# A change to a kernel

A Trainium2 kernel in raw Bass. Each change is traced through the code before it is run; then its result is given, and at the end why.

## The inputs

From the reference program:

~~~python
kernel_name = 'mk_decoder_preln_d1_seqx_r4_f5f559'
~~~

The reference program's inputs, by name, type and shape:

~~~text
x: float32 [4, 512, 512]
ctx_2048: float32 [4, 512, 512]
L0_attn_Wq: float32 [512, 2048]
L0_attn_bq: float32 [2048]
L0_attn_Wk: float32 [512, 2048]
L0_attn_bk: float32 [2048]
L0_attn_Wv: float32 [512, 2048]
L0_attn_bv: float32 [2048]
L0_attn_Wo: float32 [2048, 512]
L0_attn_bo: float32 [512]
L0_xattn_gamma: float32 []
L0_ffn_w1: float32 [1365, 512]
L0_ffn_w3: float32 [1365, 512]
L0_ffn_w2: float32 [512, 1365]
~~~

## The kernel

This version passes the check below. Parts that the changes do not touch are left out, as marked.

~~~python
from collections import namedtuple
from contextlib import ExitStack
import concourse.bass as bass
from concourse import mybir
F32 = mybir.dt.float32
F32R = mybir.dt.float32r
I32 = mybir.dt.int32
ACT = mybir.ActivationFunctionType
ALU = mybir.AluOpType
AX = mybir.AxisListType.X
P = 128
B, T, C = 4, 512, 512
CK = C // P
TJ = T // P
# ... lines 15 to 22 left out
HID = int(2 * C * 4 / 3)
HC = -(-HID // P)
HP = HC * P
# ... lines 26 to 86 left out
def decoder_block(nc, x, ctx, wk, wq, wo, wvt, bk, bq, bv_col, bo, gamma, w1t, w3t, w2t, out):
    x1_dram = nc.dram_tensor("x1_scratch", [B, T, C], F32, kind="Internal").ap()
    stat_dram = nc.dram_tensor("stat_scratch", [B, T, 2], F32, kind="Internal").ap()
# ... lines 90 to 94 left out
    with stack:
# ... lines 96 to 98 left out
        for name in (
# ... lines 100 to 107 left out
            "x1d_in0", "x1d_in1", "kd_in0", "kd_in1", "vd_in", "gam_in", "w_in", "w2_in", "x2_in", "x2_kept", "r_half", "u0_ready", "u1_ready", "u0_free", "u1_free", "gh2", "gl2", "y_ready", "st_in", "xq", "qh", "ql", "kh", "kl", "vth",
            "s_ready", "s_free", "t_ready", "t_free", "r_ready", "r_free",
            "xmx", "xrinv", "xpn", "pxh", "x3n", "x3h", "link_b",
# ... lines 111 to 113 left out
        ident = stack.enter_context(nc.sbuf_tensor("ident", [P, P], F32))
# ... lines 115 to 126 left out
        bank = [stack.enter_context(nc.psum_tensor(f"bank{i}", [P, 512], F32)) for i in range(8)]
        CREDIT = {"dve": ("y", "u0_free", "u1_free"), "pool": ("gl2",), "sp": ("y_out",)}
# ... lines 129 to 150 left out
        KB = 1024
# ... lines 152 to 185 left out
        w13 = put("w13", 0, [P, 2, CK, HID], F32R)
        vd, th = put("vd", 43 * KB, [P, C]), put("th", 45 * KB, [P, T])
# ... lines 188 to 194 left out
        x3h, x3l = put("x3h", 112 * KB, [P, CK, T], F32R), put("x3l", 120 * KB, [P, CK, T], F32R)
        kl = put("kl", 128 * KB, [P, 2, C], F32R)
        uu, gf = put("uu", 132 * KB, [P, T]), put("gf", 134 * KB, [P, T])
        gth, gtl = put("gth", 136 * KB, [P, HC, T], F32R), put("gtl", 158 * KB, [P, HC, T], F32R)
        w2 = put("w2", 180 * KB, [P, HC, C], F32R)
        mem.close()
        u_bank, y_bank = bank[5:7], [bank[7], bank[5]]
        main = Mem(x1d=x1d, kd=kd, vd=vd, qst=qst, kh=kh, kl=kl, vts=vts, pe_x=pe_x, pxh=pxh, pxl=pxl, x2=x2,
                   s=bank[0:2], t=bank[2:4], r=bank[4], ring=2)
# ... lines 204 to 237 left out
        U_PIECES = 2 * HC
# ... lines 239 to 243 left out
        def t_x3(b, t):
            return b * T_TILES + (V_TILES + 4 * XH + t)
# ... lines 246 to 251 left out
        def x3_bank(b, t):
            return bank[4 + t % 2] if b == 0 else main.t[t_x3(0, t) % 2]
# ... lines 254 to 259 left out
        def sp_head(sp, m, b, h):
# ... lines 261 to 268 left out
            for half in range(2):
                part = slice(XD * half, XD * (half + 1))
# ... lines 271 to 297 left out
        def sp_w2(sp):
            sp.wait_ge(s["out_ready"], PASSES * GROUPS * PB * HG)
            for b in range(B - PB, B):
                sp.wait_ge(s[f"x1_out{b}"], 16)
            full = HC - 1
            sp.dma_start(w2[:, 0:full, :].bitcast(F32), wq_dram[2][0:full * P, :].rearrange("(c p) n -> p c n", p=P)).then_inc(s["w2_in"], 16)
            sp.dma_start(w2[0:chunk_rows(full), full, :].bitcast(F32), wq_dram[2][full * P:HID, :]).then_inc(s["w2_in"], 16)
        def sp_w13(sp, w):
            if w == 0:
                sp.wait_ge(s["a_ready"], A["M", PASSES - 1, GROUPS - 1, CK - 1, PB - 1] + 1)
                for v in range(3):
                    sp.wait_ge(s[f"w_stored{v}"], 16 * (TERNARY // 3))
            else:
                sp.wait_ge(s["wal_pool"], wal_pool(PASSES, 0))
                sp.wait_ge(s["wbl"], CK * load(PASSES, 0))
            sp.dma_start(w13[:, w].bitcast(F32), wq_dram[w].rearrange("(c p) n -> p c n", p=P)).then_inc(s["w_in"], 16)
        def stage_b_sp(sp):
            p = PASSES - 1
            sp_w13(sp, 1)
            sp_x2_back(sp)
            sp.wait_ge(s["a_ready"], A["R", p, GROUPS - 1, CK - 1, 1] + 1)
            sp_stats(sp, 1)
            sp_head(sp, main, 1, 0)
            sp_head(sp, main, 1, 1)
            sp_x1_data(sp, p, 0)
            sp_x1_stat(sp, p, 0)
            sp_x1_data(sp, p, 1)
            sp_head(sp, main, 1, 2)
            sp_w2(sp)
            sp_x1_stat(sp, p, 1)
            sp.wait_ge(s["x2_kept"], TJ)
            sp.dma_start(main.x2[:], x1_dram[1].rearrange("(t p) c -> p t c", p=P)).then_inc(s["x2_in"], 16)
            for h in range(3, XH):
                sp_head(sp, main, 1, h)
            for b in range(2, B):
                sp_rows(sp, b, b - 2)
            sp_rows(sp, None, B - 2)
            sp_rows(sp, None, B - 1)
            sp.wait_ge(s["y_out"], 1 + 16 * TJ * B)
            sp.wait_ge(s["gate_dve"], B)
            sp.wait_ge(s["gate_pool"], B * S_TILES)
            sp.wait_ge(s["gate_sp"], 1)
        def pe_vt(pe, m, b, h):
            pe.wait_ge(s["vd_in"], b * 16 * V_TILES + 16 * (h // 2 + 1))
            pe_wait(pe, "t_free", t_v(b, h), m.ring)
            tb = m.t[t_v(0, h) % 2]
            for c in range(CK):
                mm = pe.transpose(tb[:, c * P:(c + 1) * P], m.vd[:, c * P:(c + 1) * P], ident[:])
            mm.then_inc(s["t_ready"], 1)
        def pe_wait(pe, free, index, ring):
            if index >= ring:
                pe.wait_ge(s[free], index - (ring - 1))
        def pe_pt(pe, m, b, h, q):
            pe.wait_ge(s["xpn"], b * S_TILES + (4 * h + q + 1))
            pe_wait(pe, "t_free", t_p(b, h, q), m.ring)
            tb = m.t[t_p(0, h, q) % 2]
            for c in range(CK):
                mm = pe.transpose(tb[:, c * P:(c + 1) * P], m.pe_x[:, q, c * P:(c + 1) * P], ident[:])
            mm.then_inc(s["t_ready"], 1)
        def pe_sx(pe, m, b, h, q):
            if q == 0:
                pe.wait_ge(s["ql"], b * XH + (h + 1))
                pe.wait_ge(s["kl"], b * XH + (h + 1))
            pe_wait(pe, "s_free", b * S_TILES + (4 * h + q), m.ring)
            lhs = m.qst[:, h % 2, q * P:(q + 1) * P]
            pe.matmul(m.s[q % 2][:], lhs, m.kh[:, h % 2, :], start=True, stop=False)
            pe.matmul(m.s[q % 2][:], lhs, m.kl[:, h % 2, :], start=False, stop=True).then_inc(s["s_ready"], 1)
        def pe_ret(pe, m, b, h, half):
            n = b * XH + h
            pe.wait_ge(s["t_free"], t_p(b, h, 2 * half + 1) + 1)
            if half == 0:
                pe_wait(pe, "r_free", n, 1)
            cols = slice(2 * P * half, 2 * P * (half + 1))
            for c in range(CK):
                lhs = m.vts[:, h % 4, c, :]
                pe.matmul(m.r[:, cols], lhs, m.pxh[:, c, cols], start=c == 0, stop=False)
                mm = pe.matmul(m.r[:, cols], lhs, m.pxl[:, c, cols], start=False, stop=c == CK - 1)
            mm.then_inc(s["r_ready"], 1)
        def pe_up(pe, f, piece):
            i, w = piece // 2, piece % 2
            m = chunk_rows(i)
# ... lines 379 to 405 stand in the diff
            tb = x3_bank(b, t)
            for c in range(CK):
                mm = pe.transpose(tb[:, c * P:(c + 1) * P], pe_x[:, t, c * P:(c + 1) * P], ident[:])
            mm.then_inc(s["t_ready"], 1)
        def pe_turn(pe, b, f, nxt):
            for h in range(XH):
# ... lines 412 to 418 stand in the diff
                        if q == 1 and h >= 2:
                            pe_ret(pe, main, b, h - 2, 1)
                        if q == 3 and h >= 1:
                            pe_ret(pe, main, b, h - 1, 0)
# ... lines 423 to 442 stand in the diff
            if f is not None:
                pe_down(pe, f, TJ - 1)
            if b is not None:
                for t in range(2, TJ):
                    pe_x3(pe, b, t)
        def stage_b_pe(pe):
            turns(lambda b, f, nxt: pe_turn(pe, b, f, nxt))
        def act_prep(act, m, b, h):
            n, slot = b * XH + h, h % 2
            act.wait_ge(s[f"kd_in{slot}"], b * 128 + 32 * (h // 2 + 1))
            if h >= 2 or b > 0:
                act.wait_ge(s["s_ready"], b * S_TILES + 4 * (h - 1))
            act.activation(m.kh[:, slot, :], m.kd[:, slot, :], ACT.Copy).then_inc(s["kh"], 1)
            act.wait_ge(s["xq"], n + 1)
            act.activation(m.qst[:, slot, :], m.x1d[:, slot, :], ACT.Copy).then_inc(s["qh"], 1)
        def v_tile(m, h):
            tb = m.t[t_v(0, h) % 2][:].rearrange("p (c e n) -> p e c n", e=2, n=XD)
            return tb, m.vts[:, h % 4:h % 4 + 2, :, 0:XD], m.vts[:, h % 4:h % 4 + 2, :, XD:P]
        def act_vt(act, m, b, h):
            tb, high, low = v_tile(m, h)
            act.wait_ge(s["t_ready"], t_v(b, h) + 1)
            act.activation(high, tb, ACT.Copy).then_inc(s["vth"], 1)
        def act_px(act, m, b, h, q):
            tb = m.t[t_p(0, h, q) % 2][:].rearrange("p (c n) -> p c n", n=P)
            act.wait_ge(s["t_ready"], t_p(b, h, q) + 1)
            act.activation(m.pxh[:, :, q * P:(q + 1) * P], tb, ACT.Copy).then_inc(s["pxh"], 1)
        def act_exp(act, m, b, h, q):
            act.wait_ge(s["xmx"], b * S_TILES + (4 * h + q + 1))
            act.activation(m.pe_x[:, q, :], m.s[q % 2][:], ACT.Exp, bias=xmx[:, q:q + 1],
                           accum_out=xrs[:, q:q + 1]).then_inc(s["s_free"], 1)
        def act_tanh(act, f, piece):
            i, w = piece // 2, piece % 2
            m = chunk_rows(i)
            n = f * HC + i
            if w == 0:
                act.wait_ge(s["u0_ready"], n + 1)
                act.wait_ge(s["u0_free"], 1 + n)
                act.activation(th[0:m, :], u_bank[0][0:m, :], ACT.Tanh, scale=wthr[0:m, 0, 0:1]).then_inc(s["tanh"], 1)
        def act_gate(act, f, piece):
            i, w = piece // 2, piece % 2
            m = chunk_rows(i)
            if w:
                act.wait_ge(s["u1_free"], 1 + f * HC + i + 1)
                act.activation(gth[0:m, i, :], gf[0:m, :], ACT.Copy).then_inc(s["gh2"], 1)
        def act_keep(act, f, t):
            act.wait_ge(s["x3n"], (f + 1) * TJ)
            act.wait_ge(s["y_out"], 1 + f * (16 * TJ))
            act.activation(x2res[:, t, :], x2[:, t, :], ACT.Copy).then_inc(s["x2_kept"], 1)
        def act_x3(act, b, t):
            tb = x3_bank(b, t)[:].rearrange("p (c n) -> p c n", n=P)
            act.wait_ge(s["t_ready"], t_x3(b, t) + 1)
            act.activation(x3h[:, :, t * P:(t + 1) * P], tb, ACT.Copy).then_inc(s["x3h"], 1)
        def act_turn(act, b, f, nxt):
            for n in range(S_TILES):
                h, q = n // 4, n % 4
                if f is not None:
# ... lines 499 to 509 stand in the diff
                    if n < TJ:
                        act_keep(act, f, n)
                    for piece in pieces(n - GATE_LAG):
                        act_gate(act, f, piece)
            if f is not None:
                for n in range(S_TILES, S_TILES + GATE_LAG):
                    for piece in pieces(n - TANH_LAG):
                        act_tanh(act, f, piece)
                    for piece in pieces(n - GATE_LAG):
                        act_gate(act, f, piece)
            if b is not None:
                for q in range(4):
                    act_px(act, main, b, XH - 1, q)
                if nxt is not None:
                    act_prep(act, main, nxt, 0)
                for t in range(TJ):
                    act_x3(act, b, t)
        def stage_b_act(act):
            turns(lambda b, f, nxt: act_turn(act, b, f, nxt))
        def dve_q(dve, m, b, h):
            n, slot = b * XH + h, h % 2
            dve.wait_ge(s[f"x1d_in{slot}"], b * 128 + 32 * (h // 2 + 1))
            if h == 0:
                dve.wait_ge(s["st_in"], b * 32 + 32)
            dve.tensor_scalar(m.x1d[:, slot, :], m.x1d[:, slot, :], stx[:, h, 0:1], stx[:, h, 1:2],
                              ALU.subtract, ALU.mult).then_inc(s["xq"], 1)
        def dve_vt(dve, m, b, h):
            tb, high, low = v_tile(m, h)
            dve.wait_ge(s["vth"], b * V_TILES + (h // 2 + 1))
            dve.tensor_tensor(low, tb, high.bitcast(F32), ALU.subtract).then_inc(s["t_free"], 1)
        def dve_px(dve, m, b, h, q):
            tb = m.t[t_p(0, h, q) % 2][:].rearrange("p (c n) -> p c n", n=P)
            dve.wait_ge(s["pxh"], b * S_TILES + (4 * h + q + 1))
            dve.tensor_tensor(m.pxl[:, :, q * P:(q + 1) * P], tb, m.pxh[:, :, q * P:(q + 1) * P].bitcast(F32),
                              ALU.subtract).then_inc(s["t_free"], 1)
        def dve_max(dve, m, b, h, q):
            dve.wait_ge(s["s_ready"], b * S_TILES + (4 * h + q + 1))
            dve.reduce_max(xmx[:, q:q + 1], m.s[q % 2][:], axis=AX, negate=True).then_inc(s["xmx"], 1)
        def dve_rinv(dve, m, b, h, q):
            dve.wait_ge(s["s_free"], b * S_TILES + (4 * h + q + 1))
            dve.reciprocal(xri[:, q:q + 1], xrs[:, q:q + 1]).then_inc(s["xrinv"], 1)
        def dve_ret(dve, m, b, h):
            n = b * XH + h
            rows_ = slice(XD * (h % 2), XD * (h % 2) + XD)
            dve.wait_ge(s["r_ready"], 2 * n + 2)
            dst = m.x2[rows_, h // 2, :]
            if h == 0:
                dve.wait_ge(s["x2_in"], b * 16 + 16)
            dve.tensor_tensor(dst, dst, m.r[0:XD, :], ALU.add).then_inc(s["r_half"], 1)
            dve.wait_ge(s["r_half"], n + 1)
            dve.tensor_tensor(dst, dst, m.r[XD:P, :], ALU.add).then_inc(s["r_free"], 1)
        def dve_moments(dve, m, b, t):
            dve.wait_ge(s["r_free"], b * XH + 2 * (t + 1))
            dve.bn_stats(bst_b[:, t, :], m.x2[:, t, :])
        def dve_up(dve, f, piece):
            i, w = piece // 2, piece % 2
            m = chunk_rows(i)
            n = f * HC + i
            if w == 0:
                dve.wait_ge(s["tanh"], n + 1)
                dve.wait_ge(s["u1_free"], 1 + n)
                dve.scalar_tensor_tensor(uu[0:m, :], th[0:m, :], 1.0, u_bank[0][0:m, :], ALU.add, ALU.mult).then_inc(s["u0_free"], 1)
            else:
                dve.wait_ge(s["u1_ready"], n + 1)
                dve.wait_ge(s["u0_free"], 1 + n + 1)
                dve.wait_ge(s["gl2"], 1 + n)
                dve.scalar_tensor_tensor(gf[0:m, :], uu[0:m, :], wscale[0:m, 0:1], u_bank[1][0:m, :], ALU.mult, ALU.mult).then_inc(s["u1_free"], 1)
        def dve_y(dve, f, t):
            dve.wait_ge(s["y_ready"], f * TJ + (t + 1))
            if t == 0:
                dve.wait_ge(s["x2_kept"], f * TJ + TJ)
            dve.scalar_tensor_tensor(x2res[:, t, :], y_bank[t % 2][:], wmean[:, 2:3], x2res[:, t, :],
                                     ALU.mult, ALU.add).then_inc(s["y"], 1)
        def dve_moments_back(dve, t):
            dve.wait_ge(s["x2_back"], 16)
            dve.bn_stats(bst_b[:, t, :], x2[:, t, :])
        def dve_x3(dve, b, count):
            def link(ins):
                count[0] += 1
                ins.then_inc(s["link_b"], 1)
                dve.wait_ge(s["link_b"], b * LINK_B + count[0])
            dve.wait_ge(s["r_free"], b * XH + XH)
            i = dve.bn_stats(bst_b[:, TJ - 1, :], x2[:, TJ - 1, :])
            link(i)
            gate(dve, "dve")
            for t in range(TJ):
                i = dve.bn_aggr(mv_b[:, t, :], bst_b[:, t, :])
            link(i)
            link(dve.tensor_copy(nvar_b[:], mv_b[:, :, 1]))
            newton_rsqrt(dve, link, rstd_b[:], ntmp_b[:], nvar_b[:])
            assert count[0] == LINK_B, count
        def dve_x3n(dve, b, t):
            dve.wait_ge(s["t_ready"], t_x3(b, 0))
            dve.tensor_scalar(pe_x[:, t, :], x2[:, t, :], mv_b[:, t, 0:1], rstd_b[:, t:t + 1], ALU.subtract, ALU.mult).then_inc(s["x3n"], 1)
        def dve_x3l(dve, b, t):
            tb = x3_bank(b, t)[:].rearrange("p (c n) -> p c n", n=P)
            dve.wait_ge(s["x3h"], b * TJ + (t + 1))
            dve.tensor_tensor(x3l[:, :, t * P:(t + 1) * P], tb, x3h[:, :, t * P:(t + 1) * P].bitcast(F32),
                              ALU.subtract).then_inc(s["t_free"], 1)
        def dve_turn(dve, b, f, nxt, between=None):
            for n in range(S_TILES):
                h, q = n // 4, n % 4
                if b is not None:
# ... lines 613 to 619 stand in the diff
                        dve_up(dve, f, piece)
                if b is not None:
                    if h:
# ... lines 623 to 631 stand in the diff
            if f is not None:
                for n in range(S_TILES, S_TILES + TANH_LAG):
                    for piece in pieces(n - TANH_LAG):
                        dve_up(dve, f, piece)
            if b is not None:
                dve_rinv(dve, main, b, XH - 1, 3)
                dve_px(dve, main, b, XH - 1, 0)
                dve_ret(dve, main, b, XH - 2)
                dve_px(dve, main, b, XH - 1, 1)
                dve_px(dve, main, b, XH - 1, 2)
                dve_moments(dve, main, b, TJ - 2)
                if nxt is not None:
                    dve_q(dve, main, nxt, 0)
            if f is not None:
                dve_y(dve, f, 0)
            if b is not None:
                dve_px(dve, main, b, XH - 1, 3)
                dve_ret(dve, main, b, XH - 1)
                dve_x3(dve, b, [0])
                for t in range(TJ):
                    dve_x3n(dve, b, t)
            if f is not None:
                for t in range(1, TJ - 1):
                    dve_y(dve, f, t)
            if b is not None:
                dve_x3l(dve, b, 0)
                dve_x3l(dve, b, 1)
            if f is not None:
                dve_y(dve, f, TJ - 1)
            if b is not None:
                for t in range(2, TJ):
                    dve_x3l(dve, b, t)
        def stage_b_dve(dve, link):
            def attention_rest(n):
                if n < 4:
                    dve_x1(dve, link, PASSES - 1, 1, n)
            turns(lambda b, f, nxt: dve_turn(dve, b, f, nxt, attention_rest if f == 0 else None))
        def pool_prep(pool, m, b, h):
            n, slot = b * XH + h, h % 2
            pool.wait_ge(s["kh"], n + 1)
            pool.tensor_tensor(m.kl[:, slot, :], m.kd[:, slot, :], m.kh[:, slot, :].bitcast(F32), ALU.subtract).then_inc(s["kl"], 1)
            pool.wait_ge(s["qh"], n + 1)
            pool.wait_ge(s["kl"], n + 1)
            pool.tensor_tensor(m.qst[XD:P, slot, :], m.x1d[XD:P, slot, :], m.qst[XD:P, slot, :].bitcast(F32), ALU.subtract).then_inc(s["ql"], 1)
            pool.wait_ge(s["ql"], n + 1)
        def pool_prob(pool, m, b, h, q):
            pool.wait_ge(s["xrinv"], b * S_TILES + (4 * h + q + 1))
            gate(pool, "pool")
            pool.tensor_scalar(m.pe_x[:, q, :], m.pe_x[:, q, :], xri[:, q:q + 1], gam[:], ALU.mult, ALU.mult).then_inc(s["xpn"], 1)
        def pool_up(pool, f, piece):
            i, w = piece // 2, piece % 2
            if w:
                m = chunk_rows(i)
                pool.wait_ge(s["gh2"], f * HC + (i + 1))
                pool.tensor_tensor(gtl[0:m, i, :], gf[0:m, :], gth[0:m, i, :].bitcast(F32), ALU.subtract).then_inc(s["gl2"], 1)
        def pool_turn(pool, b, f, nxt):
            for n in range(S_TILES):
                h, q = n // 4, n % 4
                if b is not None:
                    if n:
                        pool_prob(pool, main, b, (n - 1) // 4, (n - 1) % 4)
                    if q == 0 and h + 1 < XH:
                        pool_prep(pool, main, b, h + 1)
                if f is not None:
                    for piece in pieces(n - GATE_LAG):
                        pool_up(pool, f, piece)
            if b is not None:
                pool_prob(pool, main, b, XH - 1, 3)
            if f is not None:
                for n in range(S_TILES, S_TILES + GATE_LAG):
                    for piece in pieces(n - GATE_LAG):
                        pool_up(pool, f, piece)
            if nxt is not None:
                pool_prep(pool, main, nxt, 0)
        def stage_b_pool(pool):
            turns(lambda b, f, nxt: pool_turn(pool, b, f, nxt))
        def halves(ap):
            v = ap.rearrange("(p j) c -> p j c", j=TJ)
            return v[:, 0:2], v[:, 2:4]
        def sp_rows_in(sp, p, i):
# ... lines 712 to 870 left out
        def pe_gram(pe, p, i):
            for c in range(CK):
                u = A["G", p, i, c]
                pe_bank(pe, u)
                for j in range(TJ):
# ... lines 876 to 880 left out
                    mm = three_passes(pe, a_bank(u)[:], ph[:, i, j, c * P:(c + 1) * P], pl[:, i, j, c * P:(c + 1) * P],
                                      ph[:, i, j, :], pl[:, i, j, :], j == 0, j == TJ - 1)
                mm.then_inc(s["a_ready"], 1)
        def pe_m_tile(pe, p, g, c, i, ks):
# ... lines 885 to 889 left out
            for k in ks:
                if c == 0 and i == 0:
                    wait_a(pe, p, g, k)
                mm = three_passes(pe, a_bank(u)[:], gh[i][:, k, c * P:(c + 1) * P], gl[i][:, k, c * P:(c + 1) * P],
                                  wah[:, k, :], wal[:, k, :], k == 0, k == CK - 1)
            if CK - 1 in ks:
                mm.then_inc(s["a_ready"], 1)
# ... lines 897 to 899 left out
        def pe_s(pe, p, g, c):
            pe.wait_ge(s["a_free"], A["M", p, g, c, PB - 1] + 1)
            pe.wait_ge(s["wbl"], CK * load(p, g) + c + 1)
            for pr in range(2):
# ... lines 904 to 906 left out
                for h in range(2):
                    col = (2 * pr + h) * P
                    mm = three_passes(pe, pair_bank(pr)[:, 256 * h:256 * (h + 1)],
# ... lines 910 to 912 left out
                if c == CK - 1:
                    mm.then_inc(s["s_done"], 1)
        def pe_t(pe, p, g):
            for pr in range(2):
# ... lines 917 to 920 left out
                elif p:
                    pe.wait_ge(s["t_free"], t_p(0, XH - 1, 3) + 1)
                if n >= 2:
                    pe.wait_ge(s["att_free"], n - 1)
                for q in range(4):
                    mm = pe.transpose(late_bank(pr)[:, q * P:(q + 1) * P], pw[:, pr, q * P:(q + 1) * P], ident[:])
                mm.then_inc(s["att_ready"], 1)
        def pe_t_early(pe, g, pr, before):
            p = PASSES - 1
            pe.wait_ge(s["s_read"], pair(p, g, pr) + 1)
            pe.wait_ge(s["t_free"], before)
            for q in range(4):
                mm = pe.transpose(early.t[0][:, q * P:(q + 1) * P], pw[:, pr, q * P:(q + 1) * P], ident[:])
            mm.then_inc(s["att_ready"], 1)
        def pe_early_scores(pe, n):
# ... lines 936 to 939 left out
            if n == 0:
                pe_vt(pe, early, 0, 0)
            elif n % 8 == 7 and h + 1 < XH:
                pe_vt(pe, early, 0, h + 1)
# ... lines 944 to 995 left out
        def pe_y_tile(pe, p, j, i, c, ts):
# ... lines 997 to 999 left out
            for t in ts:
                if c == 0 and i == 0:
                    wait_a(pe, p, GROUPS + j, t)
                mm = three_passes(pe, a_bank(u)[:], ph[:, i, t, c * P:(c + 1) * P], pl[:, i, t, c * P:(c + 1) * P],
                                  wah[:, t, :], wal[:, t, :], t == 0, t == TJ - 1)
            if TJ - 1 in ts:
                mm.then_inc(s["a_ready"], 1)
# ... lines 1007 to 1028 left out
        def pe_r(pe, p, j):
            pe.wait_ge(s["ptl"], GROUPS * p + j + 1)
            pe.wait_ge(s["wbl"], CK * load(p, GROUPS + j + 1))
            for c in range(CK):
                for hp in range(2):
                    u = A["R", p, j, c, hp]
                    pe_bank(pe, u)
                    for h in range(2):
                        col = slice(256 * h, 256 * (h + 1))
                        head, rows_ = 2 * hp + h, slice(c * P, (c + 1) * P)
                        mm = three_passes(pe, a_bank(u)[:, col], wbh[:, head, rows_], wbl[:, head, rows_],
                                          pth[:, hp, col], ptl[:, hp, col], True, True)
                    mm.then_inc(s["a_ready"], 1)
        def pe_out(pe, p, j, i, a):
# ... lines 1043 to 1050 left out
            for c in range(CK):
                mm = three_passes(pe, late_bank(n)[:], rh[:, c, a // 2, q:q + P], rl[:, c, a // 2, q:q + P],
                                  yh[:, i, c, :], yl[:, i, c, :], c == 0, c == CK - 1)
            mm.then_inc(s["out_ready"], 1)
# ... lines 1055 to 1171 left out
        def act_early_step(act, n):
            h, q = divmod(n, 4)
            if n == 0:
                act_vt(act, early, 0, 0)
            elif n % 8 == 7 and h + 1 < XH:
                act_vt(act, early, 0, h + 1)
# ... lines 1178 to 1365 left out
        def dve_early_values(dve, n):
            h, q = divmod(n, 4)
            if n == 0:
                dve_vt(dve, early, 0, 0)
            elif n % 8 == 7 and h + 1 < XH:
                dve_vt(dve, early, 0, h + 1)
# ... lines 1372 to 1625 left out
def kernel(x, ctx_2048, L0_attn_Wq, L0_attn_bq, L0_attn_Wk, L0_attn_bk, L0_attn_Wv, L0_attn_bv, L0_attn_Wo, L0_attn_bo,
# ... lines 1627 to 1635 left out
    arrays = {
        "x": x, "ctx": ctx_2048,
        "wk": by_group(L0_attn_Wk), "wq": by_group(L0_attn_Wq),
        "wo": np.asarray(L0_attn_Wo).reshape(GROUPS, P, TJ, D).transpose(0, 2, 1, 3).reshape(GROUPS, T, D),
# ... lines 1640 to 1643 left out
        "w1t": np.asarray(L0_ffn_w1).T, "w3t": np.asarray(L0_ffn_w3).T, "w2t": np.asarray(L0_ffn_w2).T,
# ... lines 1645 to 1648 left out
    out = nc.dram_tensor("out_0", (B, T, C), F32, kind="ExternalOutput").ap()
# ... lines 1650 to 1652 left out
~~~

## The check

Each version is built for the chip and then run in the instruction-level simulator with its race detector on. The run must end, and the outputs must be finite and agree with the reference within bounds. A version can fail by a data race, a semaphore race, a deadlock, NaN or inf, wrong values, a read of memory that it has not written, or a refusal by the build. The simulator fills memory that was never written with NaN and refuses most reads of bytes that still belong to an earlier tile.

## Change 1, to the kernel above

~~~diff
--- before.py
+++ after.py
@@ -379,27 +379,31 @@
             if piece == 0:
                 pe.wait_ge(s["w_in"], 32)
                 pe.wait_ge(s["out_free"], PASSES * GROUPS * PB * HG)
-                pe.wait_ge(s["t_free"], t_x3(f, TJ))
                 pe.wait_ge(s["y"], 1 + f * TJ)
             pe.wait_ge(s[f"u{w}_free"], 1 + f * HC + i)
-            for c in range(CK):
-                lhs = w13[:, w, c, i * P:i * P + m]
-                pe.matmul(u_bank[w][0:m, :], lhs, x3h[:, c, :], start=c == 0, stop=False)
-                mm = pe.matmul(u_bank[w][0:m, :], lhs, x3l[:, c, :], start=False, stop=c == CK - 1)
+            for cols in (slice(0, T // 2), slice(T // 2, T)) if piece == 0 and f else (slice(0, T),):
+                if piece == 0:
+                    pe.wait_ge(s["t_free"], t_x3(f, cols.stop // P))
+                for c in range(CK):
+                    lhs = w13[:, w, c, i * P:i * P + m]
+                    pe.matmul(u_bank[w][0:m, cols], lhs, x3h[:, c, cols], start=c == 0, stop=False)
+                    mm = pe.matmul(u_bank[w][0:m, cols], lhs, x3l[:, c, cols], start=False, stop=c == CK - 1)
             mm.then_inc(s[f"u{w}_ready"], 1)
-        def pe_down(pe, f, t):
-            pe.wait_ge(s["gl2"], 1 + f * HC + HC)
-            if t == 0:
+        def pe_down(pe, f, t, chunks=range(HC)):
+            if 0 in chunks and t == 0:
                 pe.wait_ge(s["w2_in"], 32)
-            if t >= 2:
+            if 0 in chunks and t >= 2:
                 pe.wait_ge(s["y"], 1 + f * TJ + (t - 1))
-            if t == 1:
+            if 0 in chunks and t == 1:
                 pe.wait_ge(s["u0_free"], 1 + f * HC + HC)
-            for i in range(HC):
+            for i in chunks:
                 k = chunk_rows(i)
+                if t == 0:
+                    pe.wait_ge(s["gl2"], 1 + f * HC + i + 1)
                 pe.matmul(y_bank[t % 2][:], gth[0:k, i, t * P:(t + 1) * P], w2[0:k, i, :], start=i == 0, stop=False)
                 mm = pe.matmul(y_bank[t % 2][:], gtl[0:k, i, t * P:(t + 1) * P], w2[0:k, i, :], start=False, stop=i == HC - 1)
-            mm.then_inc(s["y_ready"], 1)
+            if HC - 1 in chunks:
+                mm.then_inc(s["y_ready"], 1)
         def pe_x3(pe, b, t):
             pe.wait_ge(s["x3n"], b * TJ + (t + 1))
             pe_wait(pe, "t_free", t_x3(b, t), 2)
@@ -412,7 +416,7 @@
                 for q in range(4):
                     if b is not None:
                         pe_sx(pe, main, b, h, q)
-                        if q == 0 and h % 2 == 0:
+                        if q == 0 and h % 2 == 0 and h:
                             pe_vt(pe, main, b, h)
                         if h:
                             pe_pt(pe, main, b, h - 1, q)
@@ -423,20 +427,28 @@
                     if f is not None:
                         for piece in pieces(4 * h + q):
                             pe_up(pe, f, piece)
+                    if b is not None and h == 0 and q == 1:
+                        pe_vt(pe, main, b, 0)
             if b is not None:
                 pe_pt(pe, main, b, XH - 1, 0)
                 pe_ret(pe, main, b, XH - 2, 1)
                 pe_pt(pe, main, b, XH - 1, 1)
+            if f is not None:
+                pe_down(pe, f, 0, range(0, HC // 2))
+            if b is not None:
                 pe_pt(pe, main, b, XH - 1, 2)
             if f is not None:
-                pe_down(pe, f, 0)
+                pe_down(pe, f, 0, range(HC // 2, HC))
             if b is not None:
                 pe_pt(pe, main, b, XH - 1, 3)
                 pe_ret(pe, main, b, XH - 1, 0)
+            if f is not None:
+                pe_down(pe, f, 1, range(0, 3))
+            if b is not None:
                 pe_ret(pe, main, b, XH - 1, 1)
             if f is not None:
-                for t in range(1, TJ - 1):
-                    pe_down(pe, f, t)
+                pe_down(pe, f, 1, range(3, HC))
+                pe_down(pe, f, 2)
             if b is not None:
                 pe_x3(pe, b, 0)
                 pe_x3(pe, b, 1)
@@ -499,11 +511,13 @@
                     for piece in pieces(n - TANH_LAG):
                         act_tanh(act, f, piece)
                 if b is not None:
-                    if q == 0 and h % 2 == 0:
+                    if q == 0 and h % 2 == 0 and h:
                         act_vt(act, main, b, h)
                     if h:
                         act_px(act, main, b, h - 1, q)
                     act_exp(act, main, b, h, q)
+                    if h == 0 and q == 1:
+                        act_vt(act, main, b, 0)
                     if q == 0 and h + 1 < XH:
                         act_prep(act, main, b, h + 1)
                 if f is not None:
@@ -613,7 +627,7 @@
                     if q == 2 and h >= 2:
                         dve_ret(dve, main, b, h - 2)
                     dve_max(dve, main, b, h, q)
-                    if q == 0 and h % 2 == 0:
+                    if q == 0 and h % 2 == 0 and h:
                         dve_vt(dve, main, b, h)
                 if f is not None:
                     for piece in pieces(n - TANH_LAG):
@@ -623,9 +637,11 @@
                         dve_px(dve, main, b, h - 1, q)
                     if n:
                         dve_rinv(dve, main, b, (n - 1) // 4, (n - 1) % 4)
+                    if h == 0 and q == 1:
+                        dve_vt(dve, main, b, 0)
                     if q == 0 and h + 1 < XH:
                         dve_q(dve, main, b, h + 1)
-                    if q == 0 and h >= 4 and h % 2 == 0:
+                    if q == 3 and h >= 4 and h % 2 == 0:
                         dve_moments(dve, main, b, (h - 4) // 2)
                     if between:
                         between(n)
~~~

### Trace

1. The hunks, in order.
   - `pe_up`: the first piece is split into column halves when `f` is nonzero. The `t_free` wait moves inside. It touches `u_bank[0]` (bank 5), `x3h` and `x3l`.
   - `pe_down`: takes `chunks`, and waits on `gl2` per chunk for t=0. It touches banks 7 and 5, `y_ready`, `w2_in`, `u0_free` and `y`.
   - `pe_turn`: `pe_vt(b, 0)` moves from n=0 to the end of n=1. `pe_down` for t=0 and t=1 is cut around `pe_pt` and `pe_ret`.
   - `act_turn` and `dve_turn`: `act_vt(b,0)` and `dve_vt(b,0)` move to n=1.
   - `dve_turn`: `dve_moments` moves from q=0 to q=3.

2. Syntax and constants. `for cols in (...) if piece == 0 and f else (slice(0, T),):` parses as one conditional expression. HID = int(4096/3) = 1365, so HC = 11, HC//2 = 5 and the last chunk has 85 rows. `rows_` with `h // 2` below TJ = 4 gives XH = 8 and 32 score tiles.

3. Does the half wait cover the half read? `t_x3(b, t)` is a base plus t, and `dve_x3l` for tile t brings `t_free` to `t_x3(f,t)+1`. The first half stops at 256, so the wait is `t_x3(f,2)`: tiles 0 and 1 are done, which are columns 0..255. The second half waits `t_x3(f,4)`. Each `dve_x3l` first waits on `x3h`, so both operands of those columns are written. ACT may be writing `x3h[:, :, 256:512]` meanwhile, but those are other bytes. Pieces 1 and up follow on the PE queue behind a wait already met.

4. Why is f=0 excluded, and is bank 5 free for f≥1? `x3_bank` puts b=0 tiles in `bank[4 + t % 2]`, and bank 5 is `u_bank[0]`. An early half there would overwrite tiles still being read; the `and f` guard keeps the full wait for f=0. For f≥1 the tiles lie in `main.t`, banks 2 and 3. Bank 5 is also `y_bank[1]`. `pe.wait_ge(s["y"], 1 + f * TJ)` still stands ahead of the first matmul, so every y read of f-1 is over.

5. Two accumulation groups in bank 5. The Trainium skill's PSUM page says a start matmul clears the written bits, not data, over the whole bank. The second half's start at c=0 comes after the first half's eighth matmul, and nothing adds to the first half again. Its data stays. `u0_ready` is raised by the last matmul of the second half; the tensor-engine page says matmuls complete in program order, so both halves are covered.

6. `pe_down` for t=0. Chunk i waits `gl2 >= 1 + f*11 + i + 1`: with f=0, values 2, 7 and 12 for i=0, 5 and 10. `pool_up` raises `gl2` once per i, after waiting `gh2` for that `gth` chunk, so a met wait covers both `gth` and `gtl`. For t=1..3 there is no `gl2` wait, but they follow t=0's chunk 10 on PE, where the wait was the full 12.

7. Are the other waits kept when t is cut? `0 in chunks` holds for `range(0, 5)` and `range(0, 3)`, so `w2_in` and `u0_free` precede the first write. `HC - 1 in chunks` holds for the pieces that end at 11, so `y_ready` rises once per t. Bank 7 stays open across `pe_pt` (banks 2 and 3). Bank 5 stays open across `pe_ret` (bank 4). No other start touches either bank between the pieces.

8. Can the earlier `pe_down` block the turn? PE now waits for chunks 0..4 before `pe_pt(XH-1, 2)`. ACT issues its trailing tanh and gate work before `act_px(XH-1, 0)`. DVE issues its trailing `dve_up` before `dve_px(XH-1, 0)`. Pool never waits on a transpose of this head. None of the producers needs `pe_pt(XH-1, 2)`. Chunks 5..10 sit where the whole of t=0 sat. `dve_y(f, 0)` precedes `dve_px(XH-1, 3)`, and PE gives `y_ready` before `pe_pt(XH-1, 3)`. The t=1 piece ahead of `pe_ret(XH-1, 1)` needs only `u0_free`, raised by `dve_up`.

9. The moved V tile. Its ring index is still the first of the turn, because `pe_pt` starts at n=4. PE, ACT and DVE all now place it at n=1, so the order of `t_ready` and `t_free` increments is unchanged. `vts` slots 0 and 1 are rewritten by ACT only after this transpose, which follows the previous batch's `pe_ret` on PE. The first reader, `pe_ret(b,0,0)` at n=7, waits `t_p(b,0,1)+1`, beyond the V tile.

10. Does the move close a cycle? At n=1 PE runs `pe_sx`, its pieces, then the V tile. ACT runs `act_exp` and then `act_vt`; DVE runs `dve_max`, `dve_up`, `dve_rinv(0)` and then `dve_vt`. `act_exp(0)` and `act_exp(1)` need only `dve_max`, which comes earlier. A cycle would need a piece 2 on PE by n=1, waiting on a `dve_up` that DVE runs only later. `pieces` is left out; 22 pieces over 32 tiles average under one per tile, so piece 2 that early is unlikely.

11. `out_free` in piece 0 at f=0. If `dve_x1` in `between(0..3)` raises it, could DVE stand at n=1 on the V tile while PE stands in piece 0? Were piece 0 at n≤1 and the count dependent on `between(3)`, the code before would already stop: `dve_max(0,2)` precedes `between(3)` and needs `pe_sx` behind piece 0. So either piece 0 is at n≥3, after the V tile, or the count does not rest on the last rows. The increment line is left out.

12. What did the old V wait order at n=0? `dve_max(0,0)` already waits on PE's `pe_sx(b,0,0)`. `dve_q(b,1)` waits on `x1d_in1`, and `act_prep(b,1)` waits on `s_ready >= b*32`. Each has its own line.

13. `dve_moments` at h=4, q=3 needs `r_free >= b*8+2`, and heads 0 and 1 returned at h=2 and h=3. At h=6 it needs heads 2 and 3, returned at h=4 and h=5. `bst_b` is read only in `dve_x3`, behind a link on a later `bn_stats`.

14. Weighing. No fault was found. The riskiest new access is the first-half matmul on `x3h`/`x3l` while later tiles are still being written, closed by `pe.wait_ge(s["t_free"], t_x3(f, cols.stop // P))` and the `and f` guard. What remains is a small chance of a cycle through the unseen `pieces` or `out_free`. The version is expected to pass.

Verdict before the run: it passes the check (chance of passing: 87 in 100).

### Result

The version passed the check. It also gave the right result on a Trainium2 chip.

## Why change 1 passed

A near version failed with a data race:

~~~text
PsumBankConflict: PSUM bank conflict (core 0): PE WRITE(bank5) and the earlier DVE READ(bank5) both use PSUM bank 5, partitions 0-31, and nothing orders them: the earlier instruction is DVE instruction #804 and engine PE is only synchronized with DVE instructions through #803.
Prior Instruction I-11311 : DVE TensorTensor wait:S[s_x3h]>=4 out=[dt.float32r@x3l_set+384:[[2048, 128], [512, 4], [1, 128]]] in=[dt.float32@bank5_set:[[512, 128], [1, 512]], dt.float32@x3h_set+384:[[2048, 128], [512, 4], [1, 128]]] op=AluOpType.subtract  update:S[s_t_free]++1
[cut]
~~~

From that version to this one:

~~~diff
--- before.py
+++ after.py
@@ -382,5 +382,5 @@
                 pe.wait_ge(s["y"], 1 + f * TJ)
             pe.wait_ge(s[f"u{w}_free"], 1 + f * HC + i)
-            for cols in (slice(0, T // 2), slice(T // 2, T)) if piece == 0 else (slice(0, T),):
+            for cols in (slice(0, T // 2), slice(T // 2, T)) if piece == 0 and f else (slice(0, T),):
                 if piece == 0:
                     pe.wait_ge(s["t_free"], t_x3(f, cols.stop // P))
~~~

The easiest place to break it is the split of the first piece in `pe_up`. The first half now waits only for `t_x3(f, 2)`, so its matmuls may start in `u_bank[0]`, which is bank 5, while x3 tiles 2 and 3 are still being handled. By the code, `x3_bank` returns `bank[4 + t % 2]` for b=0, so tile 3 of batch 0 lies in that same bank.

The near version split at f=0 as well. Its message names PE WRITE(bank5) against DVE instruction #804, a TensorTensor with `x3l_set+384` and wait `s_x3h>=4`. That is `dve_x3l(0, 3)`: column 384 is tile 3, and b*TJ + 4 is 4 for b=0. The PE writer is not named beyond its bank; the line that differs leaves only the first-half matmuls at f=0, because the second half waits for `t_x3(0, 4)`. Which instruction #803 is, the message does not say.

The line that differs, `if piece == 0 and f else (slice(0, T),)`, leaves f=0 with the full columns and a wait for `t_x3(0, 4)`, so tile 3's read is over. For f≥1 the tiles lie in `main.t`, banks 2 and 3, and the half wait need only cover the columns of `x3h` and `x3l` that the half reads, which it does. The rule, that two engines must not touch one PSUM bank and quadrant unordered, is in the message and on the Trainium skill's PSUM page.

The trace in hindsight. Step 4 decided it: it asked why f=0 is excluded and found that `u_bank[0]` is a bank of the b=0 tiles, which is the near version's conflict, though it did not name tile 3. Step 3 closed the other half, the columns read. Step 10 rested on the left-out `pieces` and an "unlikely", and step 11 on the left-out `out_free` increment; the pass shows that neither closed a cycle in this program.

To carry over. When a wait before a matmul is relaxed to cover only the columns it reads, check also what else still reads the PSUM bank it writes, for each loop index whose bank mapping differs, here b=0 against later batches.
